# A change to a kernel

A Trainium2 kernel in raw Bass. Each change is traced through the code before it is run; then its result is given, and at the end why.

## The inputs

From the reference program:

~~~python
kernel_name = 'mk_adaln_ffn_d1_seqx_r4_6d2b28'
~~~

The reference program's inputs, by name, type and shape:

~~~text
x: float32 [8, 256, 1024]
itok_B_3_7: int32 [8]
L0_cond_A: float32 [8, 1024, 16]
L0_cond_B: float32 [8, 16, 1024]
L0_ffn_W_up: float32 [1024, 1024]
L0_ffn_gate_w: float32 [4, 1024]
L0_ffn_expert_bias: float32 [4]
L0_ffn_lora_A: float32 [4, 8, 1024]
L0_ffn_lora_B: float32 [4, 1024, 8]
~~~

## The kernel

This version passes the check below.

~~~python
from contextlib import ExitStack
import concourse.bass as bass
from concourse import mybir
F32 = mybir.dt.float32
BF16 = mybir.dt.bfloat16
ALU = mybir.AluOpType
P = 128
Q = 32
BANK = 512
def adaln_ffn(nc, x, ids, cond_a, cond_b, w_up, lora_a_gate, lora_b, bias_pairs, pair_votes,
              votes_needed, out):
    NB, _, KB, T = x.shape
    NA = cond_a.shape[1]
    R = cond_a.shape[2] // KB
    H = w_up.shape[3]
    ER = lora_b.shape[0]
    E = lora_a_gate.shape[2] - ER
    NPAIR = E * (E - 1) // 2
    G = ER + NPAIR
    NP2 = NB // 2
    WCH = w_up.shape[0]
    WK = KB // WCH
    HALF = H // 2
    assert 2 * R == Q and ER == Q and 4 * Q == P and KB == 8 and NB * R == P and HALF == BANK
    assert 2 * T == BANK
    with ExitStack() as ctx:
        def sb(name, shape, dt=F32):
            return ctx.enter_context(nc.sbuf_tensor(name, shape, dt))
        def sem(name):
            return ctx.enter_context(nc.semaphore(name))
        x_sb = sb("x_sb", [P, NB, KB * T])
        w_sb = sb("w_sb", [P, WCH, WK, H])
        a_all = sb("a_all", [P, NA, KB * R])
        b_all = sb("b_all", [P, NA, KB * R])
        a_sel = sb("a_sel", [P, KB, NB, R])
        b_pad = sb("b_pad", [P, NB, KB, Q])
        lg_sb = sb("lg_sb", [P, KB, ER + E])
        spread = sb("spread", [P, NP2, P // Q, Q])
        g_sb = sb("g_sb", [P, ER + E])
        g_rows = sb("g_rows", [P, G])
        u_map = sb("u_map", [P, NP2, Q + G])
        p_map = sb("p_map", [P, NP2, BANK])
        bias_sb = sb("bias_sb", [P, 2])
        margin = sb("margin", [P, 1])
        votes32 = sb("votes32", [P, P])
        votes = sb("votes", [P, P], BF16)
        needed = sb("needed", [P, 1])
        u_part = sb("u_part", [P, 2, T])
        uz = sb("uz", [P, 2, T])
        wins = sb("wins", [P, 2, T], BF16)
        v = sb("v", [P, 2, T])
        y_ps = ctx.enter_context(nc.psum_tensor("y_ps", [P, 2, 2, BANK], F32))
        part_ps = ctx.enter_context(nc.psum_tensor("part_ps", [P, BANK], F32))
        uzd_ps = ctx.enter_context(nc.psum_tensor("uzd_ps", [P, BANK], F32))
        count_ps = ctx.enter_context(nc.psum_tensor("count_ps", [P, BANK], F32))
        setup_ps = ctx.enter_context(nc.psum_tensor("setup_ps", [P, BANK], F32))
        x_loaded = [sem(f"x_loaded{b}") for b in range(NB)]
        w_loaded = [sem(f"w_loaded{c}") for c in range(WCH)]
        a_loaded = sem("a_loaded")
        b_loaded = sem("b_loaded")
        lg_loaded = sem("lg_loaded")
        lora_b_loaded = sem("lora_b_loaded")
        small_loaded = sem("small_loaded")
        stored = sem("stored")
        cleared = sem("cleared")
        eye_ready = sem("eye_ready")
        a_ready = sem("a_ready")
        b_padded = sem("b_padded")
        margin_ready = sem("margin_ready")
        votes_ready = sem("votes_ready")
        g_done = sem("g_done")
        g_copied = sem("g_copied")
        g_rows_ready = sem("g_rows_ready")
        u_map_done = sem("u_map_done")
        u_map_ready = sem("u_map_ready")
        lora_spread = sem("lora_spread")
        p_done = sem("p_done")
        p_low_ready = sem("p_low_ready")
        p_high_ready = sem("p_high_ready")
        parts_done = sem("parts_done")
        parts_copied = sem("parts_copied")
        uzd_done = sem("uzd_done")
        uz_copied = sem("uz_copied")
        wins_ready = sem("wins_ready")
        count_done = sem("count_done")
        v_ready = sem("v_ready")
        y_done = sem("y_done")
        y_added = sem("y_added")
        block = ctx.enter_context(nc.Block())
        @block.sync
        def _(sp):
            sp.dma_start(a_all[:], cond_a).then_inc(a_loaded, 16)
            for c in range(WCH):
                sp.dma_start(w_sb[:, c], w_up[c]).then_inc(w_loaded[c], 16)
                if c == 0:
                    sp.dma_start(b_all[:], cond_b).then_inc(b_loaded, 16)
            for b in range(NB):
                sp.dma_start(x_sb[:, b], x[b]).then_inc(x_loaded[b], 16)
            for b in range(NB):
                sp.wait_ge(y_added, 2 * b + 2)
                sp.dma_start(out[b], x_sb[:, b]).then_inc(stored, 16)
            sp.wait_ge(stored, 16 * NB)
        @block.scalar
        def _(act):
            act.dma_start(lg_sb[:], lora_a_gate).then_inc(lg_loaded, 16)
            act.dma_start(p_map[Q:2 * Q, 0], lora_b[:, 0:HALF]).then_inc(lora_b_loaded, 16)
            act.dma_start(p_map[3 * Q:P, 0], lora_b[:, HALF:H]).then_inc(lora_b_loaded, 16)
            act.dma_start(bias_sb[2 * Q:2 * Q + NPAIR], bias_pairs).then_inc(small_loaded, 16)
            act.dma_start(votes32[2 * Q:2 * Q + NPAIR], pair_votes).then_inc(small_loaded, 16)
            act.dma_start(needed[:], votes_needed).then_inc(small_loaded, 16)
            def copy_parts(b):
                act.wait_ge(parts_done, b + 1)
                if b >= 2:
                    act.wait_ge(uzd_done, b - 1)
                nc.scalar.copy(u_part[:, b % 2], part_ps[:, 0:T]).then_inc(parts_copied, 1)
            def copy_uz(b):
                act.wait_ge(uzd_done, b + 1)
                if b >= 2:
                    act.wait_ge(v_ready, b - 1)
                for half in range(2):
                    nc.scalar.copy(uz[2 * Q * half:2 * Q * (half + 1), b % 2],
                                   uzd_ps[0:2 * Q, 0:T]).then_inc(uz_copied, 1)
            adapter = [act.value_load(ids[0:1, b:b + 1], min_val=0, max_val=NA - 1)
                       for b in range(NB)]
            act.wait_ge(cleared, 1)
            act.wait_ge(b_loaded, 16)
            for b in range(NB):
                at = R * (b % 2)
                nc.scalar.copy(b_pad[:, b, :, at:at + R],
                               b_all[:, bass.ds(adapter[b], 1)]
                               .rearrange("p a (k r) -> p (a k) r", k=KB)).then_inc(b_padded, 1)
            act.wait_ge(lora_b_loaded, 32)
            for row in (Q, 3 * Q):
                nc.scalar.copy(p_map[row:row + Q, 1:NP2], p_map[row:row + Q, 0].unsqueeze(1)
                               .to_broadcast([Q, NP2 - 1, HALF])).then_inc(lora_spread, 1)
            act.wait_ge(p_done, 1)
            for j in range(NP2):
                nc.scalar.copy(p_map[0:Q, j], y_ps[Q * j:Q * (j + 1), 0, 0]).then_inc(p_low_ready, 1)
                if j == 0:
                    copy_parts(0)
                    copy_uz(0)
            for b in range(1, NB):
                copy_parts(b)
                copy_uz(b)
        @block.gpsimd
        def _(pool):
            nc.gpsimd.memset(b_pad[:], 0.0).then_inc(cleared, 1)
            nc.gpsimd.memset(spread[:], 0.0).then_inc(cleared, 1)
            nc.gpsimd.memset(u_map[:, :, 0:Q], 0.0).then_inc(cleared, 1)
            pool.wait_ge(cleared, 2)
            nc.gpsimd.affine_select(out=spread[:], in_=spread[:], compare_op=ALU.not_equal, fill=1.0,
                                    base=0, pattern=[[-Q, NP2], [0, P // Q], [-1, Q]],
                                    channel_multiplier=1).then_inc(eye_ready, 1)
            pool.wait_ge(cleared, 3)
            for c in range(P // Q):
                if c:
                    pool.wait_ge(eye_ready, 1 + c)
                nc.gpsimd.affine_select(out=u_map[:, :, 0:Q], in_=u_map[:, :, 0:Q],
                                        compare_op=ALU.not_equal, fill=1.0, base=-Q * c,
                                        pattern=[[0, NP2], [-1, Q]],
                                        channel_multiplier=1).then_inc(eye_ready, 1)
        @block.vector
        def _(dve):
            adapter = [dve.value_load(ids[0:1, b:b + 1], min_val=0, max_val=NA - 1)
                       for b in range(NB)]
            dve.wait_ge(a_loaded, 16)
            for b in range(NB):
                nc.vector.tensor_copy(a_sel[:, :, b],
                                      a_all[:, bass.ds(adapter[b], 1)]
                                      .rearrange("p a (k r) -> p (a k) r", k=KB)).then_inc(a_ready, 1)
            rows = slice(2 * Q, 2 * Q + NPAIR)
            dve.wait_ge(small_loaded, 48)
            nc.vector.tensor_tensor(margin[rows], bias_sb[rows, 0:1], bias_sb[rows, 1:2],
                                    ALU.subtract).then_inc(margin_ready, 1)
            nc.vector.tensor_copy(votes[rows], votes32[rows]).then_inc(votes_ready, 1)
            dve.wait_ge(g_done, 1)
            nc.vector.tensor_copy(g_sb[:], setup_ps[:, 0:ER + E]).then_inc(g_copied, 1)
            dve.wait_ge(g_copied, 1)
            nc.vector.tensor_copy(g_rows[:, 0:ER], g_sb[:, 0:ER]).then_inc(g_rows_ready, 1)
            at = ER
            for e in range(E - 1):
                nc.vector.tensor_scalar(g_rows[:, at:at + E - 1 - e], g_sb[:, ER + e + 1:ER + E],
                                        g_sb[:, ER + e:ER + e + 1], None,
                                        ALU.subtract).then_inc(g_rows_ready, 1)
                at += E - 1 - e
            dve.wait_ge(u_map_done, 1)
            nc.vector.tensor_copy(u_map[:, :, Q:Q + G],
                                  setup_ps[:, 0:NP2 * G].rearrange("p (j g) -> p j g", j=NP2)
                                  ).then_inc(u_map_ready, 1)
            def find_wins(b):
                if b == 0:
                    dve.wait_ge(margin_ready, 1)
                dve.wait_ge(uzd_done, b + 1)
                if b >= 2:
                    dve.wait_ge(count_done, b - 1)
                nc.vector.tensor_scalar(wins[rows, b % 2], uzd_ps[rows, 0:T], margin[rows], None,
                                        ALU.is_le).then_inc(wins_ready, 1)
            def choose(b):
                dve.wait_ge(count_done, b + 1)
                dve.wait_ge(uz_copied, 2 * b + 2)
                if b >= 2:
                    dve.wait_ge(y_done, 2 * (b - 1))
                nc.vector.scalar_tensor_tensor(out=v[:, b % 2], in0=count_ps[:, 0:T],
                                               scalar=needed[:], in1=uz[:, b % 2],
                                               op0=ALU.is_ge, op1=ALU.mult).then_inc(v_ready, 1)
            def add_x(b, half):
                dve.wait_ge(y_done, 2 * b + half + 1)
                xs = x_sb[:, b].rearrange("p (h m n) -> p h m n", h=2, m=2)[:, :, half]
                nc.vector.tensor_tensor(xs, y_ps[:, half], xs, ALU.add).then_inc(y_added, 1)
            dve.wait_ge(p_done, 1)
            for j in range(NP2):
                nc.vector.tensor_copy(p_map[2 * Q:3 * Q, j],
                                      y_ps[Q * j:Q * (j + 1), 0, 1]).then_inc(p_high_ready, 1)
                if j == 0:
                    find_wins(0)
                    choose(0)
            for b in range(NB):
                add_x(b, 0)
                if b + 1 < NB:
                    find_wins(b + 1)
                    choose(b + 1)
                add_x(b, 1)
        @block.tensor
        def _(pe):
            pe.wait_ge(lg_loaded, 16)
            pe.wait_ge(a_ready, NB)
            for k in range(KB):
                mm = nc.tensor.matmul(setup_ps[:, 0:ER + E], a_sel[:, k], lg_sb[:, k],
                                      start=(k == 0), stop=(k == KB - 1))
            mm.then_inc(g_done, 1)
            def multiply_w(c):
                pe.wait_ge(w_loaded[c], 16)
                for k in range(WK * c, WK * (c + 1)):
                    for half in range(2):
                        mm = nc.tensor.matmul(y_ps[:, 0, half], a_sel[:, k],
                                              w_sb[:, c, k % WK, HALF * half:HALF * (half + 1)],
                                              start=(k == 0), stop=(k == KB - 1))
                if c == WCH - 1:
                    mm.then_inc(p_done, 1)
            def spread_g():
                pe.wait_ge(g_rows_ready, E)
                pe.wait_ge(eye_ready, 1)
                for j in range(NP2):
                    mm = nc.tensor.matmul(setup_ps[:, G * j:G * (j + 1)],
                                          spread[:, j], g_rows[:], start=True, stop=True)
                mm.then_inc(u_map_done, 1)
            def multiply_b(b):
                if b == 0:
                    pe.wait_ge(b_padded, NB)
                else:
                    pe.wait_ge(parts_copied, b)
                pe.wait_ge(x_loaded[b], 16)
                for k in range(KB):
                    c = k % 4
                    mm = nc.tensor.matmul(part_ps[Q * c:Q * (c + 1), 0:T], b_pad[:, b, k],
                                          x_sb[:, b, T * k:T * (k + 1)],
                                          start=(k < 4), stop=(k >= 4))
                mm.then_inc(parts_done, 1)
            def make_uzd(b):
                pe.wait_ge(parts_copied, b + 1)
                if b == 0:
                    pe.wait_ge(u_map_ready, 1)
                    pe.wait_ge(eye_ready, 1 + P // Q)
                else:
                    pe.wait_ge(uz_copied, 2 * b)
                    pe.wait_ge(wins_ready, b)
                nc.tensor.matmul(uzd_ps[0:Q + G, 0:T], u_map[:, b // 2], u_part[:, b % 2],
                                 start=True, stop=True).then_inc(uzd_done, 1)
            def count_votes(b):
                pe.wait_ge(wins_ready, b + 1)
                if b == 0:
                    pe.wait_ge(votes_ready, 1)
                else:
                    pe.wait_ge(v_ready, b)
                nc.tensor.matmul(count_ps[:, 0:T], votes[2 * Q:2 * Q + NPAIR],
                                 wins[2 * Q:2 * Q + NPAIR, b % 2],
                                 start=True, stop=True).then_inc(count_done, 1)
            def make_y(b, half):
                if half == 0:
                    pe.wait_ge(v_ready, b + 1)
                    pe.wait_ge(p_low_ready, b // 2 + 1)
                    pe.wait_ge(p_high_ready, b // 2 + 1)
                    if b == 0:
                        pe.wait_ge(lora_b_loaded, 32)
                        pe.wait_ge(p_low_ready, NP2)
                        pe.wait_ge(p_high_ready, NP2)
                    if b == 2:
                        pe.wait_ge(lora_spread, 2)
                if b:
                    pe.wait_ge(y_added, 2 * (b - 1) + half + 1)
                for m in range(2):
                    for side in range(2):
                        rows = slice(2 * Q * side, 2 * Q * (side + 1))
                        o = P * (2 * half + m)
                        mm = nc.tensor.matmul(y_ps[:, half, side, T * m:T * (m + 1)],
                                              p_map[rows, b // 2, o:o + P], v[rows, b % 2],
                                              start=True, stop=True)
                mm.then_inc(y_done, 1)
            for c in range(WCH):
                multiply_w(c)
                if c == 0:
                    spread_g()
            multiply_b(0)
            make_uzd(0)
            count_votes(0)
            for b in range(NB):
                if b + 1 < NB:
                    multiply_b(b + 1)
                make_y(b, 0)
                if b + 1 < NB:
                    make_uzd(b + 1)
                make_y(b, 1)
                if b + 1 < NB:
                    count_votes(b + 1)
def kernel(x, itok_B_3_7, L0_cond_A, L0_cond_B, L0_ffn_W_up, L0_ffn_gate_w, L0_ffn_expert_bias,
           L0_ffn_lora_A, L0_ffn_lora_B):
    import numpy as np
    import concourse.bacc as bacc
    from concourse.bass_utils import run_bass_kernel_spmd
    x, ids = np.asarray(x), np.asarray(itok_B_3_7)
    A, B, W = np.asarray(L0_cond_A), np.asarray(L0_cond_B), np.asarray(L0_ffn_W_up)
    gate, bias = np.asarray(L0_ffn_gate_w), np.asarray(L0_ffn_expert_bias)
    lora_a, lora_b = np.asarray(L0_ffn_lora_A), np.asarray(L0_ffn_lora_B)
    NB, T, H = x.shape
    NA, _, R = A.shape
    E, RL, _ = lora_a.shape
    KB, WCH = H // P, 4
    first = [e for e in range(E) for f in range(e + 1, E)]
    second = [f for e in range(E) for f in range(e + 1, E)]
    votes = np.zeros((len(first), P), np.float32)
    needed = np.zeros((P, 1), np.float32)
    for side in (Q, 3 * Q):
        for e in range(E):
            cols = slice(side + RL * e, side + RL * (e + 1))
            needed[cols] = E - 1 - e
            for n, (a, b) in enumerate(zip(first, second)):
                votes[n, cols] = (a == e) * 1.0 - (b == e) * 1.0
    arrays = {
        "x": x.reshape(NB, T, KB, P).transpose(0, 3, 2, 1),
        "ids": ids.reshape(1, NB),
        "cond_a": A.reshape(NA, KB, P, R).transpose(2, 0, 1, 3).reshape(P, NA, KB * R),
        "cond_b": B.reshape(NA, R, KB, P).transpose(3, 0, 2, 1).reshape(P, NA, KB * R),
        "w_up": W.reshape(H, WCH, KB // WCH, P).transpose(1, 3, 2, 0),
        "lora_a_gate": np.concatenate([lora_a.reshape(E * RL, H), gate]).reshape(E * RL + E, KB, P)
        .transpose(2, 1, 0),
        "lora_b": lora_b.transpose(0, 2, 1).reshape(E * RL, H),
        "bias_pairs": np.stack([bias[first], bias[second]], axis=1),
        "pair_votes": votes,
        "votes_needed": needed,
    }
    nc = bacc.Bacc("TRN2", target_bir_lowering=False, num_devices=1)
    arrays = {f"in_{name}": np.ascontiguousarray(a) for name, a in arrays.items()}
    ins = [nc.dram_tensor(name, a.shape, mybir.dt.from_np(a.dtype), kind="ExternalInput").ap()
           for name, a in arrays.items()]
    y = nc.dram_tensor("out_y", (NB, P, KB, T), F32, kind="ExternalOutput").ap()
    adaln_ffn(nc, *ins, y)
    r = run_bass_kernel_spmd(nc, [arrays], core_ids=[0])
    return np.ascontiguousarray(r.results[0]["out_y"].transpose(0, 3, 2, 1)).reshape(NB, T, H)
~~~

## The check

Each version is built for the chip and then run in the instruction-level simulator with its race detector on. The run must end, and the outputs must be finite and agree with the reference within bounds. A version can fail by a data race, a semaphore race, a deadlock, NaN or inf, wrong values, a read of memory that it has not written, or a refusal by the build. The simulator fills memory that was never written with NaN and refuses most reads of bytes that still belong to an earlier tile. The race detector takes semaphore waits and drains, with what follows from them, as order. Queue order serves between TensorE's matmuls and transposes, except in the row-tile case below; on another engine it does not order a compute instruction's write after an earlier compute instruction's read, whatever the distance. It also counts as data races, when nothing orders them, two engines on one PSUM bank and 32-partition quadrant, reads included; two matmuls from different row tiles of one tiling mode into one bank and quadrant; and two Pool instructions in which different Q7 cores both read or both write the same 16 partitions, the cores being counted from each operand's start partition. A wait on an engine's compute instruction covers its earlier compute instructions. Most reads of SBUF or PSUM bytes last written under another tensor's name are refused, padding included.

## Change 1, to the kernel above

~~~diff
--- before.py
+++ after.py
@@ -2,6 +2,7 @@
 import concourse.bass as bass
 from concourse import mybir
 F32 = mybir.dt.float32
+F32R = mybir.dt.float32r
 BF16 = mybir.dt.bfloat16
 ALU = mybir.AluOpType
 P = 128
@@ -38,20 +39,23 @@
         spread = sb("spread", [P, NP2, P // Q, Q])
         g_sb = sb("g_sb", [P, ER + E])
         g_rows = sb("g_rows", [P, G])
-        u_map = sb("u_map", [P, NP2, Q + G])
-        p_map = sb("p_map", [P, NP2, BANK])
+        u_map = sb("u_map", [P, NP2, P + NPAIR])
+        sums = sb("sums", [P, Q])
+        lora_sb = sb("lora_sb", [P, H])
+        p_map = sb("p_map", [P, NP2, H], F32R)
         bias_sb = sb("bias_sb", [P, 2])
         margin = sb("margin", [P, 1])
         votes32 = sb("votes32", [P, P])
         votes = sb("votes", [P, P], BF16)
         needed = sb("needed", [P, 1])
         u_part = sb("u_part", [P, 2, T])
-        uz = sb("uz", [P, 2, T])
+        uz = sb("uz", [P, 2, 2, T], F32R)
         wins = sb("wins", [P, 2, T], BF16)
-        v = sb("v", [P, 2, T])
-        y_ps = ctx.enter_context(nc.psum_tensor("y_ps", [P, 2, 2, BANK], F32))
+        v = sb("v", [P, 2, 2, T], F32R)
+        y_ps = ctx.enter_context(nc.psum_tensor("y_ps", [P, 2, 2 * BANK], F32))
+        p_ps = y_ps[:, 1]
         part_ps = ctx.enter_context(nc.psum_tensor("part_ps", [P, BANK], F32))
-        uzd_ps = ctx.enter_context(nc.psum_tensor("uzd_ps", [P, BANK], F32))
+        uz_ps = ctx.enter_context(nc.psum_tensor("uz_ps", [P, BANK], F32))
         count_ps = ctx.enter_context(nc.psum_tensor("count_ps", [P, BANK], F32))
         setup_ps = ctx.enter_context(nc.psum_tensor("setup_ps", [P, BANK], F32))
         x_loaded = [sem(f"x_loaded{b}") for b in range(NB)]
@@ -64,6 +68,7 @@
         stored = sem("stored")
         cleared = sem("cleared")
         eye_ready = sem("eye_ready")
+        sums_ready = sem("sums_ready")
         a_ready = sem("a_ready")
         b_padded = sem("b_padded")
         margin_ready = sem("margin_ready")
@@ -73,14 +78,17 @@
         g_rows_ready = sem("g_rows_ready")
         u_map_done = sem("u_map_done")
         u_map_ready = sem("u_map_ready")
+        lora_high_ready = sem("lora_high_ready")
+        lora_low_ready = sem("lora_low_ready")
         lora_spread = sem("lora_spread")
         p_done = sem("p_done")
+        p_high_ready = sem("p_high_ready")
         p_low_ready = sem("p_low_ready")
-        p_high_ready = sem("p_high_ready")
         parts_done = sem("parts_done")
         parts_copied = sem("parts_copied")
         uzd_done = sem("uzd_done")
-        uz_copied = sem("uz_copied")
+        uz_high_ready = sem("uz_high_ready")
+        uz_low_ready = sem("uz_low_ready")
         wins_ready = sem("wins_ready")
         count_done = sem("count_done")
         v_ready = sem("v_ready")
@@ -103,10 +111,9 @@
         @block.scalar
         def _(act):
             act.dma_start(lg_sb[:], lora_a_gate).then_inc(lg_loaded, 16)
-            act.dma_start(p_map[Q:2 * Q, 0], lora_b[:, 0:HALF]).then_inc(lora_b_loaded, 16)
-            act.dma_start(p_map[3 * Q:P, 0], lora_b[:, HALF:H]).then_inc(lora_b_loaded, 16)
-            act.dma_start(bias_sb[2 * Q:2 * Q + NPAIR], bias_pairs).then_inc(small_loaded, 16)
-            act.dma_start(votes32[2 * Q:2 * Q + NPAIR], pair_votes).then_inc(small_loaded, 16)
+            act.dma_start(lora_sb[Q:2 * Q], lora_b).then_inc(lora_b_loaded, 16)
+            act.dma_start(bias_sb[0:NPAIR], bias_pairs).then_inc(small_loaded, 16)
+            act.dma_start(votes32[0:NPAIR], pair_votes).then_inc(small_loaded, 16)
             act.dma_start(needed[:], votes_needed).then_inc(small_loaded, 16)
             def copy_parts(b):
                 act.wait_ge(parts_done, b + 1)
@@ -117,9 +124,10 @@
                 act.wait_ge(uzd_done, b + 1)
                 if b >= 2:
                     act.wait_ge(v_ready, b - 1)
-                for half in range(2):
-                    nc.scalar.copy(uz[2 * Q * half:2 * Q * (half + 1), b % 2],
-                                   uzd_ps[0:2 * Q, 0:T]).then_inc(uz_copied, 1)
+                nc.scalar.copy(uz[:, b % 2, 0], uz_ps[:, 0:T]).then_inc(uz_high_ready, 1)
+            act.wait_ge(lora_b_loaded, 16)
+            nc.scalar.copy(p_map[Q:2 * Q], lora_sb[Q:2 * Q].unsqueeze(1)
+                           .to_broadcast([Q, NP2, H])).then_inc(lora_high_ready, 1)
             adapter = [act.value_load(ids[0:1, b:b + 1], min_val=0, max_val=NA - 1)
                        for b in range(NB)]
             act.wait_ge(cleared, 1)
@@ -129,13 +137,12 @@
                 nc.scalar.copy(b_pad[:, b, :, at:at + R],
                                b_all[:, bass.ds(adapter[b], 1)]
                                .rearrange("p a (k r) -> p (a k) r", k=KB)).then_inc(b_padded, 1)
-            act.wait_ge(lora_b_loaded, 32)
-            for row in (Q, 3 * Q):
-                nc.scalar.copy(p_map[row:row + Q, 1:NP2], p_map[row:row + Q, 0].unsqueeze(1)
-                               .to_broadcast([Q, NP2 - 1, HALF])).then_inc(lora_spread, 1)
+            act.wait_ge(lora_low_ready, 1)
+            nc.scalar.copy(p_map[3 * Q:P, 1:NP2], p_map[3 * Q:P, 0].bitcast(F32).unsqueeze(1)
+                           .to_broadcast([Q, NP2 - 1, H])).then_inc(lora_spread, 1)
             act.wait_ge(p_done, 1)
             for j in range(NP2):
-                nc.scalar.copy(p_map[0:Q, j], y_ps[Q * j:Q * (j + 1), 0, 0]).then_inc(p_low_ready, 1)
+                nc.scalar.copy(p_map[0:Q, j], p_ps[Q * j:Q * (j + 1)]).then_inc(p_high_ready, 1)
                 if j == 0:
                     copy_parts(0)
                     copy_uz(0)
@@ -146,7 +153,7 @@
         def _(pool):
             nc.gpsimd.memset(b_pad[:], 0.0).then_inc(cleared, 1)
             nc.gpsimd.memset(spread[:], 0.0).then_inc(cleared, 1)
-            nc.gpsimd.memset(u_map[:, :, 0:Q], 0.0).then_inc(cleared, 1)
+            nc.gpsimd.memset(sums[:], 0.0).then_inc(cleared, 1)
             pool.wait_ge(cleared, 2)
             nc.gpsimd.affine_select(out=spread[:], in_=spread[:], compare_op=ALU.not_equal, fill=1.0,
                                     base=0, pattern=[[-Q, NP2], [0, P // Q], [-1, Q]],
@@ -155,10 +162,14 @@
             for c in range(P // Q):
                 if c:
                     pool.wait_ge(eye_ready, 1 + c)
-                nc.gpsimd.affine_select(out=u_map[:, :, 0:Q], in_=u_map[:, :, 0:Q],
-                                        compare_op=ALU.not_equal, fill=1.0, base=-Q * c,
-                                        pattern=[[0, NP2], [-1, Q]],
+                nc.gpsimd.affine_select(out=sums[:], in_=sums[:], compare_op=ALU.not_equal, fill=1.0,
+                                        base=-Q * c, pattern=[[-1, Q]],
                                         channel_multiplier=1).then_inc(eye_ready, 1)
+            pool.wait_ge(eye_ready, 1 + P // Q)
+            for at in (0, 2 * Q):
+                nc.gpsimd.tensor_copy(u_map[:, :, at:at + Q], sums[:].unsqueeze(1)
+                                      .to_broadcast([P, NP2, Q])).then_inc(sums_ready, 1)
+                pool.wait_ge(sums_ready, 1 + at // (2 * Q))
         @block.vector
         def _(dve):
             adapter = [dve.value_load(ids[0:1, b:b + 1], min_val=0, max_val=NA - 1)
@@ -168,7 +179,12 @@
                 nc.vector.tensor_copy(a_sel[:, :, b],
                                       a_all[:, bass.ds(adapter[b], 1)]
                                       .rearrange("p a (k r) -> p (a k) r", k=KB)).then_inc(a_ready, 1)
-            rows = slice(2 * Q, 2 * Q + NPAIR)
+            dve.wait_ge(lora_b_loaded, 16)
+            dve.wait_ge(lora_high_ready, 1)
+            nc.vector.tensor_tensor(p_map[3 * Q:P, 0], lora_sb[Q:2 * Q],
+                                    p_map[Q:2 * Q, 0].bitcast(F32),
+                                    ALU.subtract).then_inc(lora_low_ready, 1)
+            rows = slice(0, NPAIR)
             dve.wait_ge(small_loaded, 48)
             nc.vector.tensor_tensor(margin[rows], bias_sb[rows, 0:1], bias_sb[rows, 1:2],
                                     ALU.subtract).then_inc(margin_ready, 1)
@@ -184,40 +200,54 @@
                                         ALU.subtract).then_inc(g_rows_ready, 1)
                 at += E - 1 - e
             dve.wait_ge(u_map_done, 1)
-            nc.vector.tensor_copy(u_map[:, :, Q:Q + G],
-                                  setup_ps[:, 0:NP2 * G].rearrange("p (j g) -> p j g", j=NP2)
-                                  ).then_inc(u_map_ready, 1)
+            g_spread = setup_ps[:, 0:NP2 * G].rearrange("p (j g) -> p j g", j=NP2)
+            for at in (Q, 3 * Q):
+                nc.vector.tensor_copy(u_map[:, :, at:at + ER],
+                                      g_spread[:, :, 0:ER]).then_inc(u_map_ready, 1)
+            nc.vector.tensor_copy(u_map[:, :, P:P + NPAIR],
+                                  g_spread[:, :, ER:G]).then_inc(u_map_ready, 1)
             def find_wins(b):
                 if b == 0:
                     dve.wait_ge(margin_ready, 1)
                 dve.wait_ge(uzd_done, b + 1)
                 if b >= 2:
                     dve.wait_ge(count_done, b - 1)
-                nc.vector.tensor_scalar(wins[rows, b % 2], uzd_ps[rows, 0:T], margin[rows], None,
+                nc.vector.tensor_scalar(wins[rows, b % 2], setup_ps[rows, 0:T], margin[rows], None,
                                         ALU.is_le).then_inc(wins_ready, 1)
+            def split_uz(b):
+                dve.wait_ge(uz_high_ready, b + 1)
+                nc.vector.tensor_tensor(uz[:, b % 2, 1], uz_ps[:, 0:T],
+                                        uz[:, b % 2, 0].bitcast(F32),
+                                        ALU.subtract).then_inc(uz_low_ready, 1)
             def choose(b):
                 dve.wait_ge(count_done, b + 1)
-                dve.wait_ge(uz_copied, 2 * b + 2)
+                dve.wait_ge(uz_low_ready, b + 1)
                 if b >= 2:
                     dve.wait_ge(y_done, 2 * (b - 1))
-                nc.vector.scalar_tensor_tensor(out=v[:, b % 2], in0=count_ps[:, 0:T],
-                                               scalar=needed[:], in1=uz[:, b % 2],
+                nc.vector.scalar_tensor_tensor(out=v[:, b % 2],
+                                               in0=count_ps[:, 0:T].unsqueeze(1)
+                                               .to_broadcast([P, 2, T]),
+                                               scalar=needed[:], in1=uz[:, b % 2].bitcast(F32),
                                                op0=ALU.is_ge, op1=ALU.mult).then_inc(v_ready, 1)
             def add_x(b, half):
                 dve.wait_ge(y_done, 2 * b + half + 1)
-                xs = x_sb[:, b].rearrange("p (h m n) -> p h m n", h=2, m=2)[:, :, half]
+                xs = x_sb[:, b, H // P * T // 2 * half:H // P * T // 2 * (half + 1)]
                 nc.vector.tensor_tensor(xs, y_ps[:, half], xs, ALU.add).then_inc(y_added, 1)
             dve.wait_ge(p_done, 1)
             for j in range(NP2):
-                nc.vector.tensor_copy(p_map[2 * Q:3 * Q, j],
-                                      y_ps[Q * j:Q * (j + 1), 0, 1]).then_inc(p_high_ready, 1)
+                dve.wait_ge(p_high_ready, j + 1)
+                nc.vector.tensor_tensor(p_map[2 * Q:3 * Q, j], p_ps[Q * j:Q * (j + 1)],
+                                        p_map[0:Q, j].bitcast(F32),
+                                        ALU.subtract).then_inc(p_low_ready, 1)
                 if j == 0:
                     find_wins(0)
+                    split_uz(0)
                     choose(0)
             for b in range(NB):
                 add_x(b, 0)
                 if b + 1 < NB:
                     find_wins(b + 1)
+                    split_uz(b + 1)
                     choose(b + 1)
                 add_x(b, 1)
         @block.tensor
@@ -232,7 +262,7 @@
                 pe.wait_ge(w_loaded[c], 16)
                 for k in range(WK * c, WK * (c + 1)):
                     for half in range(2):
-                        mm = nc.tensor.matmul(y_ps[:, 0, half], a_sel[:, k],
+                        mm = nc.tensor.matmul(p_ps[:, HALF * half:HALF * (half + 1)], a_sel[:, k],
                                               w_sb[:, c, k % WK, HALF * half:HALF * (half + 1)],
                                               start=(k == 0), stop=(k == KB - 1))
                 if c == WCH - 1:
@@ -259,42 +289,42 @@
             def make_uzd(b):
                 pe.wait_ge(parts_copied, b + 1)
                 if b == 0:
-                    pe.wait_ge(u_map_ready, 1)
-                    pe.wait_ge(eye_ready, 1 + P // Q)
+                    pe.wait_ge(u_map_ready, 3)
+                    pe.wait_ge(sums_ready, 2)
                 else:
-                    pe.wait_ge(uz_copied, 2 * b)
+                    pe.wait_ge(uz_low_ready, b)
                     pe.wait_ge(wins_ready, b)
-                nc.tensor.matmul(uzd_ps[0:Q + G, 0:T], u_map[:, b // 2], u_part[:, b % 2],
-                                 start=True, stop=True).then_inc(uzd_done, 1)
+                nc.tensor.matmul(uz_ps[:, 0:T], u_map[:, b // 2, 0:P], u_part[:, b % 2],
+                                 start=True, stop=True)
+                nc.tensor.matmul(setup_ps[0:NPAIR, 0:T], u_map[:, b // 2, P:P + NPAIR],
+                                 u_part[:, b % 2], start=True, stop=True).then_inc(uzd_done, 1)
             def count_votes(b):
                 pe.wait_ge(wins_ready, b + 1)
                 if b == 0:
                     pe.wait_ge(votes_ready, 1)
                 else:
                     pe.wait_ge(v_ready, b)
-                nc.tensor.matmul(count_ps[:, 0:T], votes[2 * Q:2 * Q + NPAIR],
-                                 wins[2 * Q:2 * Q + NPAIR, b % 2],
+                nc.tensor.matmul(count_ps[:, 0:T], votes[0:NPAIR],
+                                 wins[0:NPAIR, b % 2],
                                  start=True, stop=True).then_inc(count_done, 1)
             def make_y(b, half):
                 if half == 0:
                     pe.wait_ge(v_ready, b + 1)
                     pe.wait_ge(p_low_ready, b // 2 + 1)
-                    pe.wait_ge(p_high_ready, b // 2 + 1)
-                    if b == 0:
-                        pe.wait_ge(lora_b_loaded, 32)
-                        pe.wait_ge(p_low_ready, NP2)
-                        pe.wait_ge(p_high_ready, NP2)
+                    pe.wait_ge(lora_low_ready, 1)
                     if b == 2:
-                        pe.wait_ge(lora_spread, 2)
+                        pe.wait_ge(lora_spread, 1)
+                elif b == 0:
+                    pe.wait_ge(p_low_ready, NP2)
                 if b:
                     pe.wait_ge(y_added, 2 * (b - 1) + half + 1)
-                for m in range(2):
-                    for side in range(2):
-                        rows = slice(2 * Q * side, 2 * Q * (side + 1))
-                        o = P * (2 * half + m)
-                        mm = nc.tensor.matmul(y_ps[:, half, side, T * m:T * (m + 1)],
-                                              p_map[rows, b // 2, o:o + P], v[rows, b % 2],
-                                              start=True, stop=True)
+                for o in range(KB // 2 * half, KB // 2 * (half + 1)):
+                    at = T * (o % (KB // 2))
+                    for part in range(2):
+                        mm = nc.tensor.matmul(y_ps[:, half, at:at + T],
+                                              p_map[:, b // 2, P * o:P * (o + 1)],
+                                              v[:, b % 2, part],
+                                              start=(part == 0), stop=(part == 1))
                 mm.then_inc(y_done, 1)
             for c in range(WCH):
                 multiply_w(c)
~~~

### Trace

1. Hunks in order.
- F32R is added.
- Buffers: u_map becomes [P, NP2, P+NPAIR]; sums and lora_sb are new; p_map (width H), uz and v become F32R, and uz and v gain a part axis; y_ps is [P, 2, 1024] with p_ps = y_ps[:, 1]; uzd_ps becomes uz_ps.
- Semaphores: sums_ready, lora_high_ready, lora_low_ready, uz_high_ready, uz_low_ready are new; uz_copied goes.
- ACT: one lora DMA; bias and votes move to row 0; copy_uz makes one copy; lora high copy, spread copy and P copy change.
- Pool: an identity in sums, then two copies into u_map.
- DVE: lora low, three u_map copies, find_wins on setup_ps, split_uz, wider choose, contiguous add_x, P low.
- PE: W into p_ps, two matmuls in make_uzd, votes at row 0, make_y over full K with two parts.

2. Sizes. The asserts give R=16, NB=8, KB=8, T=256, HALF=512, H=1024, NP2=4. PSUM: y_ps 4 banks, then part, uz, count and setup, 8 in all. SBUF grows by about 8 KiB (p_map) + 4 (lora_sb) + 2 (uz) + 2 (v) plus small pieces, on top of x_sb at 64 KiB and w_sb at 32 KiB; no tight total is in sight.

3. u_map: is every column written before make_uzd(0)? Pool writes 0:32 and 64:96, DVE writes 32:64, 96:128 and 128:128+NPAIR. PE waits `u_map_ready, 3` and `sums_ready, 2`. The column sets are disjoint, so the two writing engines do not overlap. On Pool, the memset of sums precedes `wait_ge(cleared, 3)`; the selects wait 1+c, so c=1 needs 2 and c=3 needs 4; the copies wait 5. All operands start at partition 0, so every Q7 core keeps its own partitions. The affine pattern leaves sums[p, q]=1 where p mod 32 = q, what the old columns held.

4. Lora chain. ACT waits `lora_b_loaded, 16`, which matches one DMA, and writes p_map[32:64] for all j. DVE waits for lora_high_ready and computes p_map[96:128, 0] from lora_sb[32:64] and p_map[32:64, 0]. Both SBUF inputs start at partition 32, so the mixed-quadrant hang of the Trainium skill's VectorE page does not arise. ACT then waits lora_low_ready and fills 1:4, reading index 0 only. Can this cycle? Before the low subtraction, DVE needs DMAs and lora_high_ready, which ACT posts first; ACT then needs Pool and DMAs before its lora_low wait. No cycle.

5. P split. multiply_w fills banks 2 and 3; p_done follows its last matmul. ACT copies quadrant j of both banks into p_map[0:32, j]; DVE waits p_high_ready j+1, then subtracts from the same quadrant. While DVE is on quadrant j, ACT can be only on j+1 or later. The Trainium skill's PSUM page puts a collision at one bank and one quadrant, so these two stay apart. The subtraction has one PSUM input and one SBUF input.

6. Does make_y overwrite p_ps too early? make_y(0,0) writes banks 0 and 1, untouched by p_ps. make_y(0,1) writes banks 2 and 3 behind `elif b == 0: pe.wait_ge(p_low_ready, NP2)`. The fourth p_low increment follows all DVE reads and, through p_high_ready 4, all ACT reads.

7. Are p_map's operands complete? For b=0: p_low_ready 1 covers rows 0:32 and 64:96 at j=0; lora_low_ready 1 covers rows 96:128 and, through its own wait, 32:64. At b=2 lora_spread 1 and p_low_ready 2 cover j=1, and for j=2,3 p_low reached 4 earlier. All 128 rows are written.

8. make_uzd pair. The first matmul writes uz_ps, the second setup_ps[0:NPAIR], and uzd_done sits on the second. A wait on it covers both. Is setup_ps still being read when b=0? u_map_ready 3 follows all three DVE reads of g_spread. For b=3 the waits are uz_low_ready 3 and wins_ready 3: split_uz(2) comes after uz_high_ready 3, so both the ACT read and the DVE read of uz_ps are over, and find_wins(2) has left setup_ps. ACT and DVE reads of uz_ps are themselves serialized by `uz_high_ready, b + 1`.

9. uz reuse, trip b=2, slot 0. copy_uz(2) waits v_ready 1, after choose(0) read the slot. split_uz(2) rewrites part 1 on DVE, where queue order does not serve after choose(0)'s read. Its wait uz_high_ready 3 comes after ACT passed v_ready 1, so the order follows through ACT. choose waits `uz_low_ready, b + 1` before reading. v slot 0 is rewritten after y_done 2, both halves of make_y(0). u_part is rewritten after uzd_done b-1, behind both matmuls.

10. Wait cycle at the start. ACT: p_high 1, copy_parts(0), copy_uz(0), p_high 2..4. DVE: p_low 1, find_wins(0), split_uz(0), choose(0), p_low 2..4, add_x(0,0). PE: uzd(0), count(0), multiply_b(1), make_y(0,0), uzd(1) needing parts_copied 2, which ACT reaches after p_high 4, then make_y(0,1) with p_low 4, then count(1). DVE's choose(1) needs count_done 2, and PE gets there without add_x(0,1). Middle: make_y(1,1) needs y_added 2, given by add_x(0,1) on y_done 2. At b=7 no further call is made. It drains.

11. Values. Rows of p_map are P high, lora high, P low, lora low; uz rows are u, g, u, g; needed and votes are filled for columns 32.. and 96.., so the mask agrees in both halves, and the u rows compare 0 >= 0. make_y adds parts high and low. Column tile o lands at 256*(o mod 4) in half o//4; add_x takes x_sb[1024*half: ...], the same k-major layout. Each group is start then stop in succession; a later start in the bank clears bits, not data. Decisions in wins still use fp32 matmuls.

12. Legality. Both make_y operands are F32R, each written by a compute engine as F32R and never by DMA; the ACT and DVE reads of p_map use bitcast to F32. How far an F32R write rounds, the Trainium skill does not say; if hi is rounded, lo recovers the rest. Each make_y matmul stays in one bank, with N=256. The votes matmul, K=NPAIR at row 0, is alone in count_ps, and make_y now uses full rows, so no row tiles mix.

13. Forecast: a pass. The riskiest new access is make_y(0,1) over the banks of p_ps, closed by `pe.wait_ge(p_low_ready, NP2)`; the remaining doubt is F32R precision and its acceptance by the build.

Verdict before the run: it passes the check (chance of passing: 85 in 100).

### Result

The version passed the check.

## Why change 1 passed

A near version failed with a data race:

~~~text
PsumBankConflict: PSUM bank conflict (core 0): Activation READ(uz_ps) and the earlier DVE READ(uz_ps) both use PSUM bank 5, partitions 0-31, and nothing orders them: the earlier instruction is DVE instruction #21 and engine Activation is only synchronized with DVE instructions through #19.
[cut]
~~~

From that version to this one:

~~~diff
--- before.py
+++ after.py
@@ -213,5 +213,5 @@
                 if b >= 2:
                     dve.wait_ge(count_done, b - 1)
-                nc.vector.tensor_scalar(wins[rows, b % 2], uz_ps[rows, T:2 * T], margin[rows], None,
+                nc.vector.tensor_scalar(wins[rows, b % 2], setup_ps[rows, 0:T], margin[rows], None,
                                         ALU.is_le).then_inc(wins_ready, 1)
             def split_uz(b):
@@ -297,5 +297,5 @@
                 nc.tensor.matmul(uz_ps[:, 0:T], u_map[:, b // 2, 0:P], u_part[:, b % 2],
                                  start=True, stop=True)
-                nc.tensor.matmul(uz_ps[0:NPAIR, T:2 * T], u_map[:, b // 2, P:P + NPAIR],
+                nc.tensor.matmul(setup_ps[0:NPAIR, 0:T], u_map[:, b // 2, P:P + NPAIR],
                                  u_part[:, b % 2], start=True, stop=True).then_inc(uzd_done, 1)
             def count_votes(b):
~~~

The change most easily breaks where the pair margins are read. ACT's `copy_uz` and DVE's `find_wins` both start once `uzd_done` reaches b + 1, and neither waits for the other. The message states the rule: ACT and DVE reads of one PSUM bank and the same partitions, with nothing ordering them, are a conflict. The Trainium skill's PSUM page agrees, counting reads against reads as collisions even at different columns.

In the near version `find_wins` read `uz_ps[rows, T:2 * T]`, the bank `copy_uz` reads; the message names uz_ps, bank 5, partitions 0-31, an Activation read against an earlier DVE read. DVE instruction #21 is likely `find_wins(0)`.

Here `make_uzd` puts the margins in `setup_ps[0:NPAIR, 0:T]` and `find_wins` reads `setup_ps[rows, 0:T]`, another bank, which ACT never reads. `setup_ps` is free by then: `pe.wait_ge(u_map_ready, 3)` follows DVE's last read of `g_spread`. The remaining DVE read of uz_ps, in `split_uz`, waits `uz_high_ready, b + 1`, set by ACT's copy.

Before the change, `uzd_ps` was read by ACT at partitions 0:64 and by DVE from partition 64, so different quadrants protected it.

The trace in hindsight. The forecast was right. Step 8 decides it: it has `find_wins` on setup_ps, checks that bank is free, and serializes the ACT and DVE reads of uz_ps through `uz_high_ready, b + 1`. It does not spell out that sharing uz_ps would collide, and step 13 names p_ps as riskiest instead.

Step 10's sentence "DVE's choose(1) needs count_done 2, and PE gets there without add_x(0,1)" holds: `make_y(0, 1)` does not wait on y_added, because its `if b:` skips that wait at b = 0.

The pass settles step 13's doubt about F32R precision and acceptance by the build for this check; a chip run is not run.

To carry over. When a change lets ScalarE and VectorE read one matmul result, check whether both reads touch the same PSUM bank and 32-partition quadrant; different columns do not separate them, so they need different banks, different quadrants or a semaphore.
